# A change to a kernel

A Trainium2 kernel in raw Bass for eight cores. Each change is traced through the code before it is run; then its result is given, and at the end why.

## The inputs

From the reference program:

~~~python
kernel_name = 'mk_hybrid_d1_jaxref_r8_e373a1'
~~~

The reference program's inputs, by name, type and shape, before any split over the cores:

~~~text
L0_attn_a_x: float32 [2, 1024, 128]
L0_attn_a_W_q: float32 [128, 1024]
L0_attn_a_W_k: float32 [128, 1024]
L0_attn_a_W_v: float32 [128, 1024]
L0_attn_a_content_bias: float32 [16, 64]
L0_attn_a_relative_bias: float32 [16, 64]
L0_attn_a_W_rel: float32 [64, 64]
L0_attn_a_b_rel: float32 [64]
L0_attn_a_W_o: float32 [1024, 128]
L0_attn_a_b_o: float32 [128]
L0_attn_b_w_qkv: float32 [128, 384]
L0_attn_b_b_qkv: float32 [384]
L0_attn_b_w_out: float32 [128, 128]
L0_attn_b_b_out: float32 [128]
L0_ffn_W_r: float32 [128, 128]
L0_ffn_W_k: float32 [128, 128]
L0_ffn_W_v: float32 [128, 128]
L0_ffn_mu_r: float32 [128]
L0_ffn_mu_k: float32 [128]
~~~

## The kernel

This version passes the check below. Parts that the changes do not touch are left out, as marked.

~~~python
from contextlib import ExitStack
import numpy as np
import concourse.bass as bass
from concourse import mybir
P = 128
E = 128
NB, NT = 2, 1024
CORES = 8
QUARTERS = CORES // NB
OWN = NT // QUARTERS
NQ = OWN + 1
BLK = NT // P
H, D = 16, 64
NP_ = H // 2
# ... lines 15 to 24 left out
HH = H // HALVES
# ... lines 26 to 37 left out
UNIT_SLOTS = [(0, 4), (3, 2), (0, 3)]
KEY_BLOCKS = [1, 2, 3, 4, 5, 0, 6, 7]
KEY_POS = [(0, 3), (3, 2), (5, 3)]
KEY_SLOTS = [(0, 3), (3, 2), (0, 3)]
# ... lines 42 to 51 left out
QSEL = 3
# ... lines 53 to 65 left out
REST = [("bo", E), ("bout", E), ("wr_t", E), ("wk_t", E), ("wv2_t", E), ("mu", 2), ("wqkv", 3 * E), ("wq_swap", E),
        ("bkv", 2 * E), ("bq", 2), ("rot_cos", BLK * DB), ("rot_sin", BLK * DB), ("wout", NP_ * E),
        ("cos_q", NQ), ("sin_q", NQ), ("keep", BLK), ("has_prev", 1), ("in_quad", QUADS)]
# ... lines 69 to 89 left out
def layouts(i):
# ... lines 91 to 100 left out
    whole = {
# ... lines 102 to 110 left out
        "wout": w_out,
# ... lines 112 to 117 left out
    for core in range(CORES):
# ... lines 119 to 122 left out
        at = order[FIRST_Q:FIRST_Q + NQ]
# ... lines 124 to 133 left out
def need(eng, semaphore, n):
    if n > 0:
        eng.wait_ge(semaphore, n)
def program(nc, ins, out_dram, xn_dram, rel_dram, rotated_dram):
    ctx = ExitStack()
    with ctx:
# ... lines 140 to 143 left out
        def sems(text):
            return [sem(name) for name in text.split()]
        ps = ctx.enter_context(nc.psum_tensor("ps", [P, 8, 512], F32))
# ... lines 147 to 156 left out
        R = {n: rest_in[:, s] for n, s in rest_at.items()}
        wout = R["wout"].rearrange("p (g e) -> p g e", e=E)
# ... lines 159 to 175 left out
        xw = sb("xw", [P, NC * NW * E + 2 * (NQ - OWN) * NP_])
        xwin = xw[:, 0:NC * NW * E].rearrange("p (c w e) -> p c w e", c=NC, w=NW)
        qt = sb("qt", [P, 2, CH])
        kt = sb("kt", [P, 2, 2, CK])
# ... lines 180 to 182 left out
        arena = sb("arena", [P, 2 * 2 * BLK * NQ])
# ... lines 184 to 200 left out
        kbuf = sb("kbuf", [P, 2 * SLOTS * E + NT])
        kf, kneg = (kbuf[:, k * SLOTS * E:(k + 1) * SLOTS * E].rearrange("p (k e) -> p k e", e=E) for k in range(2))
        kT = kbuf[:, 2 * SLOTS * E:]
        g_rel = kbuf[:, 0:RELW]
        c_rel = kbuf[:, RELW:2 * RELW]
        cd_rel = kbuf[0:D, 2 * RELW:3 * RELW]
        relkey = kbuf[:, 3 * RELW:3 * RELW + 2 * DELTAS]
        late = sb("late", [P, 2 * SLOTS * E + 2 * BLK * E])
        k_turn = late[:, 0:2 * SLOTS * E].rearrange("p (a t) -> p a t", a=2)
        rk = late[:, 2 * SLOTS * E:2 * SLOTS * E + BLK * E].rearrange("p (k e) -> p k e", e=E)
        v_tok = late[:, 2 * SLOTS * E + BLK * E:].rearrange("p (k e) -> p k e", e=E)
        mq = xw[:, 0:QUADS * NQ].rearrange("p (i t) -> p i t", t=NQ)
        rqx = xw[:, QUADS * NQ:QUADS * NQ + NP_ * NQ].rearrange("p (g t) -> p g t", g=NP_)
        rm_flat = rm[:].rearrange("p k a w h -> p (k a w h)")
        EARLY_POS = KEY_POS[0][1]
        LATE_POS = BLK - EARLY_POS
        r_early = rm_flat[:, 0:EARLY_SLOTS * ROWG * NQ].rearrange("p (k h t) -> p k h t", k=EARLY_SLOTS, h=ROWG)
        r_late = arena[:, 0:LATE_SLOTS * ROWG * NQ].rearrange("p (k h t) -> p k h t", k=LATE_SLOTS, h=ROWG)
        FEATS = ROWG * DB * DB
        pt_flat = pt[:].rearrange("p g t -> p (g t)")
        wf_of = lambda v, n: v.rearrange("p (h k a d) -> p h k a d", h=ROWG, k=n, a=DB)
        wf_early = [wf_of(pt_flat[:, i * EARLY_POS * FEATS:(i + 1) * EARLY_POS * FEATS], EARLY_POS) for i in range(QUADS - 1)]
        after_early = (QUADS - 1) * EARLY_POS * FEATS
        after_ring = LATE_SLOTS * ROWG * NQ
        wf_late = [wf_of(pt_flat[:, after_early:after_early + LATE_POS * FEATS], LATE_POS)]
        wf_late += [wf_of(arena[:, after_ring + i * LATE_POS * FEATS:after_ring + (i + 1) * LATE_POS * FEATS], LATE_POS) for i in range(QUADS - 2)]
        wf_late += [wf_of(wvo[:].rearrange("p h e -> p (h e)"), BLK)]
        z_early = band[:, 0:(NP_ // 2) * NQ].rearrange("p (g t) -> p g t", t=NQ)
        sm_flat, pr_flat = (t[:].rearrange("p a k h w -> p (a k h w)") for t in (sm, pr))
        q_neg = sm_flat[:, 0:2 * NQ].rearrange("p (a t) -> p a t", a=2)
        q_rot = sm_flat[:, 2 * NQ:3 * NQ]
        q_elu = pr_flat[:, 0:2 * NQ].rearrange("p (a t) -> p a t", a=2)
        qt_flat = qt[:].rearrange("p a t -> p (a t)")
# ... lines 234 to 242 stand in the diff
        kt_bufs = [kt[:, b] for b in range(2)] + [late[:, b * 2 * CK:(b + 1) * 2 * CK].rearrange("p (a t) -> p a t", a=2) for b in range(2)]
        qt_bufs = [qt[:, b] for b in range(2)] + [late[:, 4 * CK:4 * CK + CH], fx[:].rearrange("p k t -> p (k t)")[:, BLK * (1 + P) - CH:]]
        x_loaded = [sem(f"x_loaded{half}") for half in range(2)]
        wq_t_loaded = [sem(f"wq_t_loaded{half}") for half in range(2)]
        ident_loaded, fold_loaded, band_loaded, mask_loaded, value_loaded, rest_loaded = sems(
            "ident_loaded fold_loaded band_loaded mask_loaded value_loaded rest_loaded")
        kt_cleared = sem("kt_cleared")
        cleared, weights_ready, residual_ready = sems("cleared weights_ready residual_ready")
        idle_zeroed = sem("idle_zeroed")
        st0, mv0, lnv0, rstd0, xt_ps, xt_ev, xt_halo = sems("st0 mv0 lnv0 rstd0 xt_ps xt_ev xt_halo")
        xn0 = [sem(f"xn0_{half}") for half in range(2)]
        guard_stored, xn_stored = sems("guard_stored xn_stored")
        win_in = [sem(f"win_in{c}") for c in range(NC)]
        relkey_ps, relkey_ev, cd_ready, g_ps, g_ev, c_ps, c_ev, r_ps, r_ev = sems(
            "relkey_ps relkey_ev cd_ready g_ps g_ev c_ps c_ev r_ps r_ev")
        REL_PARTS = [(0, 0, 2), (0, 2, 4), (1, 0, 4)]
        rel_stored = [sem(f"rel_stored{g}") for g in range(len(REL_PARTS))]
        rm_in = [sem(f"rm_in{g}") for g in range(len(REL_PARTS))]
        rel_stored_late = sem("rel_stored_late")
        rm_in_late = [sem(f"rm_in_late{half}") for half in range(HALVES)]
        rm_dve, rm_pool = sems("rm_dve rm_pool")
        wvo_ps, wvo_ev = sems("wvo_ps wvo_ev")
        (q_ps, q_ev, k_ps, k_ev, s_ps, s_added, mx_done, sub_done, exp_done, sum_done, rec_done, norm_done, pt_ps, pt_ev,
         pv_ps, ze_ev, zo_ev, y_ps, x1_done) = sems(
            "q_ps q_ev k_ps k_ev s_ps s_added mx_done sub_done exp_done sum_done rec_done norm_done pt_ps pt_ev "
            "pv_ps ze_ev zo_ev y_ps x1_done")
        (f_st, f_mv, f_ln, f_rstd, f_xh, f_tps, f_tev, f_prevd, f_mixd, f_kps, f_rps, f_relu, f_sq, f_abs, f_exp, f_l1, f_ls, f_sig,
         f_vps, f_gate, f_out, f_back) = sems(
            "f_st f_mv f_ln f_rstd f_xh f_tps f_tev f_prevd f_mixd f_kps f_rps f_relu f_sq f_abs f_exp f_l1 f_ls f_sig f_vps f_gate f_out "
            "f_back")
        (b_st, b_mv, b_ln, b_rstd, b_xh, b_tps, b_tev, b_kps, b_vps, b_k, b_min, b_v, b_exp, b_elu, b_kt, b_t2, b_rot,
         key_kept) = sems(
# ... lines 275 to 282 stand in the diff
        flat = lambda v: v.rearrange("p k e -> p (k e)")
        blocks = lambda v: v.rearrange("p (k e) -> p k e", e=E)
        def unit_rows(u):
            first, n = UNITS[u]
            slot, whole = UNIT_SLOTS[u]
            return first, n, slice(slot + whole - n, slot + whole), slice(first * P, (first + n) * P)
        def unit_blocks(u):
            first, n = UNITS[u]
            return [0, 6, 7] if u == 2 else list(range(first, first + n))
        def unit_all(u):
            slot, n = UNIT_SLOTS[u]
            return n, slice(slot, slot + n)
        def key_rows(u):
            pos, n = KEY_POS[u]
            slot = KEY_SLOTS[u][0]
            return pos, n, slice(slot, slot + n)
        GATE_BANK, KEY_BANK, MID_BANK = (3, 0, 0), (4, 3, 3), (3, 3, 3)
        K_BANK, V_BANK = ((4, 0), (0, 0), (0, 0)), ((3, 0), (0, 2), (3, 0))
        def part(bank, k, n):
            return ps[:, bank, k * P:(k + n) * P]
        def gate_bank(u, k, n):
            return part(GATE_BANK[u], k, n)
        def key_bank(u, k, n):
            return part(KEY_BANK[u], k, n)
        def mid_bank(u, k, n):
            return part(MID_BANK[u], k, n)
        def k_bank(u, k, n):
            return part(K_BANK[u][0], K_BANK[u][1] + k, n)
        def v_bank(u, k, n):
            return part(V_BANK[u][0], V_BANK[u][1] + k, n)
        STEPS = [(k, 0) for k in range(CB)] + [(k, 1) for k in range(CB)]
        NS = len(STEPS)
        WINS = P // SUB // 2
        def step_view(c, v, par):
            if c == 0:
                k, part = divmod(v, 2)
                first = k * P + part * WINS * SUB
# ... lines 320 to 329 left out
        ACT_BANK, Z_BANKS, OUT_BANK, QUERY_BANKS = 5, (2, 4), 3, (2, 7)
        x4 = ps[:, OUT_BANK, 0:QSEL * E].rearrange("p (k e) -> p k e", e=E)
# ... lines 332 to 360 left out
        def _(sp):
# ... lines 362 to 372 left out
            def store_rel(g):
                half, lo, hi = REL_PARTS[g]
                sp.wait_ge(r_ev, half * CB + hi)
                dst = rel_dram[half, lo * P:hi * P, :].rearrange("(k p) w -> p k w", p=P)
                sp.dma_start(dst, rel_sb[:, lo:hi, half, :]).then_inc(rel_stored[g], 16)
            def load_windows(half, lo, hi, signal):
                for j in range(P // SUB):
                    src = bass.AP(tensor=rel_dram.tensor, offset=(half * NT + lo * P + j * SUB) * HALFW,
                                  ap=[[HALFW - HH, SUB], [P * HALFW, hi - lo], [1, WIN * HH]])
                    sp.dma_start(rm[j * SUB:(j + 1) * SUB, lo:hi, half].rearrange("p k w h -> p k (w h)"), src).then_inc(signal, 16)
# ... lines 383 to 413 left out
            for r in range(ROWG):
                by_quad = bass.AP(tensor=rotated_dram.tensor, offset=r * DB * NQ, ap=[[ROWG * DB * NQ, QUADS], [NQ, DB], [1, NQ]])
# ... lines 416 to 418 left out
            for pair in range(NP_):
                src = rotated_dram[pair * 2 * DB:(pair + 1) * 2 * DB, :].unsqueeze(1).broadcast_to([2 * DB, DB, NQ])
                sp.dma_start(rqx[:, pair, :], src).then_inc(rot_in, 16)
# ... lines 422 to 425 left out
        def _(pool):
            g = nc.gpsimd
            for view in (relkey, fx[:, 0, 0:1]):
                g.memset(view, 0.0).then_inc(cleared, 1)
            for view in (ones[:], one[:]):
                g.memset(view, 1.0).then_inc(cleared, 1)
            def prepare_weights():
                g.wait_ge(rest_loaded, 16)
                g.tensor_scalar(mu_rest[:], R["mu"], -1.0, 1.0, ALU.mult, ALU.add).then_inc(weights_ready, 1)
                g.wait_ge(weights_ready, 1)
                for k, w in enumerate((R["wr_t"], R["wk_t"])):
                    g.tensor_scalar(mixed_w[:, k, 0, :], w, R["mu"][:, k:k + 1], None, ALU.mult)
                    ins_ = g.tensor_scalar(mixed_w[:, k, 1, :], w, mu_rest[:, k:k + 1], None, ALU.mult)
# ... lines 439 to 441 left out
                g.tensor_tensor(x_tok[:], x_tok[:], R["bo"].unsqueeze(1).broadcast_to([P, BLK, E]), ALU.add).then_inc(residual_ready, 1)
            def add_mask(k, half):
                v = rm[:, k, half]
                g.tensor_tensor(v, v, mask[:, k, :].unsqueeze(2).broadcast_to(list(v.shape)), ALU.add).then_inc(rm_pool, 1)
# ... lines 446 to 449 left out
            def norm(n):
                v = pr[:, n % 2].rearrange("p k h w -> p (k h) w")
                g.wait_ge(rec_done, n + 1)
                g.tensor_tensor(v, v, rtot[:, n % 2].unsqueeze(2).broadcast_to([P, CB * 2, WIN]), ALU.mult).then_inc(norm_done, 1)
            def residual_first():
                n = UNITS[0][1]
                g.wait_ge(f_gate, 1)
                g.tensor_tensor(x_tok[:, 0:n, :], f_e[:, 0:n], x1[:, 0:n], ALU.add).then_inc(f_out, 1)
            def rotation(u):
                pos, n, at = key_rows(u)
                g.wait_ge(b_elu, u + 1)
                need(g, b_rot, u)
# ... lines 462 to 465 left out
                g.tensor_tensor(t1, src, table(rot_cos[:, pos:pos + n, :], DB), ALU.mult)
                for odd in range(2):
                    ins_ = g.tensor_tensor(t2[:, :, :, odd::2], src[:, :, :, 1 - odd::2],
                                           table(rot_sin[:, pos:pos + n, odd::2], DB // 2), ALU.mult)
                ins_.then_inc(b_t2, 1)
                g.wait_ge(b_t2, u + 1)
                g.tensor_tensor(rk[:, pos:pos + n].rearrange("p k (h d) -> p k h d", d=DB), t1, t2, ALU.add).then_inc(b_rot, 1)
            def features(dst, quad, pos, n, signal):
                for r in range(ROWG):
                    head = r * QUADS + quad
                    at = slice(head * DB, (head + 1) * DB)
                    ins_ = g.tensor_tensor(dst[:, r],
                                           rk[:, pos:pos + n, at].unsqueeze(3).broadcast_to([P, n, DB, DB]),
                                           v_tok[:, pos:pos + n, at].unsqueeze(2).broadcast_to([P, n, DB, DB]), ALU.mult)
                ins_.then_inc(signal, 1)
            def early_features(i):
                features(wf_early[i], EARLY_QUADS[i], 0, EARLY_POS, wf_first)
            def late_features(quad, pos, n):
                at = pos - (EARLY_POS if quad in EARLY_QUADS else 0)
                features(wf_late[quad][:, :, at:at + n], quad, pos, n, wf_next)
            def bias_rows():
                g.wait_ge(f_out, 1)
                g.tensor_tensor(xq, x_tok[:, 0:QSEL, :], R["bout"].unsqueeze(1).broadcast_to([P, QSEL, E]), ALU.add).then_inc(xq_biased, 1)
            def turn_queries():
                g.wait_ge(qp_swap, 1)
                g.tensor_scalar(q_neg[:, 1, :], q_elu[:, 1, :], 0.0, None, ALU.min).then_inc(qp_neg, 1)
                g.tensor_scalar(q_elu[:, 1, :], q_elu[:, 1, :], 0.0, None, ALU.max).then_inc(qp_turn, 1)
                g.wait_ge(qp_turn, 1)
                g.wait_ge(qp_exp, 2)
                g.tensor_tensor(q_elu[:, 1, :], q_elu[:, 1, :], q_neg[:, 1, :], ALU.add).then_inc(qp_turn, 1)
                g.wait_ge(qp_turn, 2)
                g.wait_ge(qp_elu, 1)
                g.tensor_tensor(q_rot, q_elu[:, 0, :], R["cos_q"], ALU.mult)
                g.tensor_tensor(q_turn, q_elu[:, 1, :], R["sin_q"], ALU.mult).then_inc(qp_turn, 1)
                g.wait_ge(qp_turn, 3)
                g.tensor_tensor(q_rot, q_rot, q_turn, ALU.add).then_inc(qp_rot, 1)
            def gather(pair):
                quad, slot = divmod(pair, 2)
                g.wait_ge(z_ev, 2 * (2 + quad) + slot + 1)
                if quad in EARLY_QUADS[:2]:
                    g.tensor_tensor(z_sb[:, slot, :], z_sb[:, slot, :], z_early[:, pair - 2, :], ALU.add).then_inc(z_whole, 1)
# ... lines 507 to 512 stand in the diff
                ins_ = g.tensor_scalar(xn[:, k, :], x_tok[:, k, :], mv[:, k, 0:1], rstd[:, k:k + 1], ALU.subtract, ALU.mult)
            ins_.then_inc(xn0[1], 1)
            g.wait_ge(xn0[1], 1)
            for b in range(2, 4):
                g.memset(kt_bufs[b][D:P, 0, :], 0.0).then_inc(kt_cleared, 1)
                g.memset(kt_bufs[b][0:D, 1, :], 0.0).then_inc(kt_cleared, 1)
            g.wait_ge(kt_cleared, 4)
            g.wait_ge(mask_loaded, 16)
            g.wait_ge(rm_in[0], 64)
            add_mask(1, 0)
            g.wait_ge(rm_in[1], 64)
            add_mask(3, 0)
            for c in range(NC):
                for p in range(NP_ + 1):
                    if p < NP_:
                        sub_max(c * NP_ + p)
                    if (c, p) == (0, 2):
                        g.wait_ge(rm_in[2], 64)
                        add_mask(1, 1)
                    if (c, p) == (0, 3):
                        add_mask(3, 1)
                    if p >= 1:
                        norm(c * NP_ + p - 1)
                    if (c, p) == (1, 4):
                        residual_first()
                if c == 0:
                    prepare_weights()
                    for half in range(HALVES):
                        g.wait_ge(rm_in_late[half], 64)
                        for k in range(CB, BLK):
                            add_mask(k, half)
                    g.wait_ge(rm_pool, CB + HALVES * CB)
                    g.wait_ge(rm_dve, CB)
                    g.memset(idle_late, 0.0).then_inc(idle_zeroed, 1)
            rotation(0)
            turn_queries()
            g.wait_ge(b_v, 1)
            g.wait_ge(b_rot, 1)
            g.wait_ge(pv_ps, NC * NS)
            for i in range(len(EARLY_QUADS)):
# ... lines 553 to 559 stand in the diff
            late_features(0, *KEY_POS[1])
            rotation(2)
            g.wait_ge(b_v, 3)
            g.wait_ge(b_rot, 3)
            g.wait_ge(x1_done, 4)
            late_features(0, *KEY_POS[2])
            late_features(1, EARLY_POS, LATE_POS)
            g.wait_ge(rot_in, 16 * NP_)
            gather(0)
            gather(1)
            late_features(2, EARLY_POS, LATE_POS)
# ... lines 571 to 578 stand in the diff
            def stay_warm(idle, n, bank):
                for _ in range(n):
                    t.matmul(ps[:, bank, :], idle[:, 0:P], idle, start=True, stop=True)
            t.wait_ge(idle_zeroed, 1)
            stay_warm(idle_early, WARM_START[0], 7)
            t.wait_ge(fold_loaded, 16)
            t.matmul(ps[:, 2, 0:DELTAS], fold[0:D, fold_at["w_rel"]], fold[0:D, fold_at["enc"]], start=True, stop=True).then_inc(relkey_ps, 1)
            stay_warm(idle_early, WARM_START[1], 7)
            def constant_rows():
                t.wait_ge(cleared, CLEARED)
                t.wait_ge(cd_ready, 1)
                for half in range(HALVES):
                    mm = t.matmul(ps[:, half, 0:HALFW], ones[:], cd_rel[:, half * HALFW:(half + 1) * HALFW], start=True, stop=True)
                mm.then_inc(c_ps, 1)
            def folded_keys(half):
                t.wait_ge(wq_t_loaded[half], 16)
                for g in range(HH // 2):
                    col = g * 2 * DELTAS
                    mm = t.matmul(ps[:, 3 + half, col:col + 2 * DELTAS], wq_t[:, half * HH // 2 + g, :], relkey, start=True, stop=True)
                mm.then_inc(g_ps, 1)
            def turn_rows(half):
                t.wait_ge(xn0[half], 1)
                for k in range(CB):
                    mm = t.transpose(ps[:, 6 + half, k * P:(k + 1) * P], xn[:, half * CB + k, :], ident[:])
                mm.then_inc(xt_ps, 1)
            def relative_half(k, half, bank):
                return t.matmul(ps[:, bank, 0:HALFW], xT[:, HALO + k * P:HALO + (k + 1) * P],
                                g_rel[:, half * HALFW:(half + 1) * HALFW], start=True, stop=True)
            def relative(k):
                relative_half(k, 0, R_LATE[k])
                relative_half(k, 1, R_LATE[k] + 1).then_inc(r_ps, 1)
            t.wait_ge(ident_loaded, 16)
            turn_rows(0)
            t.wait_ge(relkey_ev, 1)
# ... lines 613 to 627 left out
            def proj(c, p):
                n = c * NP_ + p
                need(t, q_ev, n)
                t.matmul(ps[:, 0, :], wq[:, p * P:(p + 1) * P], xT[:, HALO + c * CH:HALO + (c + 1) * CH], start=True, stop=True).then_inc(q_ps, 1)
                need(t, k_ev, n - 1 if n < AHEAD[0] else n)
# ... lines 633 to 636 left out
            def scores(c, p):
# ... lines 638 to 640 left out
                need(t, s_added, n - 1)
# ... lines 642 to 650 left out
            def turn_probs(c, p):
                n = c * NP_ + p
                t.wait_ge(norm_done, n + 1)
                need(t, pt_ev, n)
# ... lines 655 to 657 left out
            def value_weights(k):
                for g in range(HH // 2):
                    for par in range(2):
                        rows = slice(par * D, (par + 1) * D)
                        pair = k * HH // 2 + g
                        mm = t.matmul(ps[:, 3 + par, g * P:(g + 1) * P], wv_t[rows, pair, :], wo[rows, pair, :], start=True, stop=True)
                mm.then_inc(wvo_ps, 1)
            def weigh_values(c, v):
                n = c * NS + v
                evicted = n if (c, v) == (1, NS - 1) else n - 1
                need(t, ze_ev, evicted)
                need(t, zo_ev, evicted)
                k, part = divmod(v, 2) if c == 0 else STEPS[v]
                windows = range(part * WINS, (part + 1) * WINS) if c == 0 else range(P // SUB)
                pairs = slice(0, NP_) if c == 0 else slice(part * 4, part * 4 + 4)
# ... lines 673 to 687 left out
            def turn_in(u):
                first, n, at, _ = unit_rows(u)
                t.wait_ge(f_xh, u + 1)
                need(t, f_ls, u)
# ... lines 692 to 703 left out
            def key(u):
                first, n, at, _ = unit_rows(u)
                if u == 1:
                    t.wait_ge(r_dve, len(FOURTH))
# ... lines 708 to 731 left out
            def turn_mid(u):
# ... lines 733 to 735 left out
                need(t, f_gate, u + 1 if u else 0)
# ... lines 737 to 765 left out
            def project_query(k):
                t.wait_ge(b_tev, 1)
                w = (R["wqkv"][:, 0:E], R["wq_swap"])[k]
                t.matmul(ps[:, QUERY_BANKS[k], 0:NQ], w, x3[:, FIRST_Q:FIRST_Q + NQ], start=True, stop=True).then_inc(qp_ps, 1)
            def den(n):
# ... lines 771 to 775 left out
                bank = fourth_bank(n)
                users = [k for k in range(n) if fourth_bank(k) == bank]
                if users and users[-1] not in ALL_ACT:
                    t.wait_ge(r_dve, divided(users[-1]) + 1)
                need(t, ln_done, n)
                for r in range(ROWG):
                    rows = slice(r * P // ROWG, (r + 1) * P // ROWG)
                    mm = t.matmul(ps[:, ACT_BANK + r if r < ACT_ROWS else bank, 0:NQ], kT[rows, pos * P:(pos + 1) * P], mq[rows, quad, :],
                                  start=True, stop=True)
                    if r == (ACT_ROWS - 1 if n < STEPS_B - 1 else 1):
                        mm.then_inc(den_a, 1)
                mm.then_inc(den_d, 1)
            def z(n):
                phase = phase_of(n)
                first, end = PHASES[phase]
                if n in (0, EARLY) or weights_for(n) > weights_for(n - 1):
                    t.wait_ge(wf_first if n < EARLY else wf_next, weights_for(n))
                if n not in ALL_ACT and n < STEPS_B - 1:
                    t.wait_ge(r_dve, divided(n) + 1)
                t.wait_ge(r_act, n + 1)
                for pair in range(2):
                    if n == STEPS_B - 1 and pair:
                        t.wait_ge(r_dve, divided(n) + 1)
                        t.wait_ge(r_act, n + 2)
                    if n == first:
                        need(t, z_ev, 2 * phase - 1 + pair)
                    for h in range(2):
                        r = 2 * pair + h
                        mm = t.matmul(ps[h * D:(h + 1) * D, Z_BANKS[pair], 0:NQ], feature_weights(n, r), recips(n)[:, r, :],
                                      start=(n == first), stop=(n == end - 1))
                    if n == end - 1:
                        mm.then_inc(z_ps, 1)
            def residual():
                t.wait_ge(b_v, len(UNITS))
# ... lines 810 to 824 stand in the diff
            BEHIND = {1: turn_in, 2: gate_key, 3: value}
            t.wait_ge(band_loaded, 16)
            t.wait_ge(r_ev, CB)
            t.wait_ge(xt_ev, 2)
            t.wait_ge(xt_halo, 2)
            proj(0, 0)
            t.wait_ge(r_ev, HALVES * CB)
            for p in range(1, AHEAD[0]):
                proj(0, p)
            for c in range(NC):
                for p in range(NP_):
                    scores(c, p)
                    if c == 0 and p in (3, 4):
                        t.wait_ge(value_loaded, 16)
                        need(t, wvo_ev, 2 * (p - 3))
                        value_weights(p - 3)
                    if p + AHEAD[c] < NP_:
                        proj(c, p + AHEAD[c])
                    if c == 0 and p == NP_ - 3:
                        proj(1, 0)
                    if c == 0 and p == NP_ - 1:
                        proj(1, 1)
                    if p >= 2:
                        if c == 1 and p == 2:
                            t.wait_ge(x1_done, 2)
                            t.wait_ge(rest_loaded, 16)
                        if c == 1 and p == NP_ - 1:
                            t.wait_ge(win_in[c], 32)
                            t.wait_ge(pt_ev, c * NP_ + NP_ // 2)
                            t.wait_ge(k_ev, NC * NP_)
                            weigh_values(c, 0)
                        turn_probs(c, p - 2)
                    if c == 1 and p in BEHIND:
                        BEHIND[p](0)
# ... lines 859 to 913 left out
            t.wait_ge(r_dve, 4)
# ... lines 915 to 924 left out
            z(0)
            value(1)
            den(6)
            turn_in(2)
            z(1)
            gate_mixed(2)
            turn_mid(1)
            z(2)
            key_mixed(2)
            project(1)
            value(2)
            den(7)
            z(3)
            turn_keys(1)
            den(8)
            z(4)
            z(5)
            turn_mid(2)
            den(9)
            project(2)
            z(6)
            z(7)
            den(10)
            turn_keys(2)
            z(8)
            residual()
            den(11)
            z(9)
            OUT_AFTER = {PHASE_ENDS[2 + quad] + after + k: 2 * quad + k for quad, after in ((0, 3), (1, 4), (2, 4)) for k in range(2)}
            for n in range(EARLY + 1, STEPS_B):
                if n + 2 < STEPS_B:
                    den(n + 2)
                z(n)
                if n in OUT_AFTER:
# ... lines 959 to 964 stand in the diff
            t.transpose(ps[:, 6, 0:P], xh4[:, 0, :], ident[:])
            for k in range(1, QSEL):
                mm = t.transpose(ps[:, 1, k * P:(k + 1) * P], xh4[:, k, :], ident[:])
            mm.then_inc(f_tps, 1)
            stay_warm(idle_late, WARM_END[2], 5)
            t.wait_ge(f_back, LAST)
            t.wait_ge(f_tev, LAST)
            t.wait_ge(weights_ready, 2)
            for back in range(2):
                mm = t.matmul(ps[:, 2, 0:OWN], mixed_w[:, 1, back, :], fx4[:, P - back:P - back + OWN], start=(back == 0), stop=(back == 1))
            mm.then_inc(f_kps, 1)
            for k in range(OWN // P):
                for back in range(2):
                    at = (k + 1) * P - back
                    mm = t.matmul(ps[:, 0, k * P:(k + 1) * P], fx4[:, at:at + P], mixed_w[:, 0, back, :], start=(back == 0), stop=(back == 1))
            mm.then_inc(f_rps, 1)
            stay_warm(idle_late, WARM_END[3], 5)
            t.wait_ge(f_sq, LAST)
            for k in range(OWN // P):
                mm = t.matmul(ps[:, 4, k * P:(k + 1) * P], k4[:, k, :], R["wv2_t"], start=True, stop=True)
            mm.then_inc(f_vps, 1)
        @block.scalar
        def _(act):
            a = nc.scalar
            a.preload_act_table_set("natural_log_exp_and_others")
            def keep_relkey():
                a.wait_ge(fold_loaded, 16)
                a.wait_ge(cleared, CLEARED)
                a.wait_ge(relkey_ps, 1)
                for h in range(2):
                    rows = slice(h * D, (h + 1) * D)
                    ins_ = a.activation(relkey[rows, h * DELTAS:(h + 1) * DELTAS], ps[rows, 2, 0:DELTAS], ACT.Identity,
                                        bias=fold[rows, fold_at["brel"]])
                ins_.then_inc(relkey_ev, 1)
# ... lines 999 to 1022 left out
            def evac_proj(c, p):
                n = c * NP_ + p
                buf = p % AHEAD[c]
                if n >= AHEAD[0]:
                    a.wait_ge(q_ps, n + 1)
                    need(a, s_ps, p - AHEAD[0] + 1 if c == 0 else n - 1 if p >= 2 else AHEAD[0] + p + 1)
# ... lines 1029 to 1034 left out
            def exp_s(c, p):
                n = c * NP_ + p
                a.wait_ge(sub_done, n + 1)
                need(a, pt_ps, n - 1)
# ... lines 1039 to 1046 left out
            def evac_even(c, v):
                a.wait_ge(pv_ps, c * NS + v + 1)
                need(a, y_ps, 2 * c)
# ... lines 1050 to 1153 left out
            def log(n):
                if n in ALL_ACT:
                    a.wait_ge(den_d, n + 1)
                    a.activation(recips(n)[:, ACT_ROWS, :], ps[:, fourth_bank(n), 0:NQ], ACT.Ln)
                else:
                    a.wait_ge(den_a, n + 1)
                a.activation(recips(n)[:, 0:ACT_ROWS, :], ps[:, ACT_BANK:ACT_BANK + ACT_ROWS, 0:NQ], ACT.Ln).then_inc(ln_done, 1)
            def inverse(n):
                v = recips(n)[:, 0:ROWG if n in ALL_ACT else ACT_ROWS, :]
                a.wait_ge(ln_done, n + 1)
                a.activation(v, v, ACT.Exp, scale=-1.0).then_inc(r_act, 1)
            def copy_sums(phase):
                for slot in range(2):
                    a.wait_ge(z_ps, 2 * phase + slot + 1)
                    if phase < 2:
                        dst = z_early[:, 2 * phase + slot, :]
                    else:
                        need(a, g_done, 2 * (phase - 3) + slot + 1)
                        dst = z_sb[:, slot, :]
                    a.copy(dst, ps[:, Z_BANKS[slot], 0:NQ]).then_inc(z_ev, 1)
# ... lines 1174 to 1181 left out
            a.activation(q_elu[:, 1, :], ps[:, QUERY_BANKS[1], 0:NQ], ACT.Identity, bias=R["bq"][:, 1:2]).then_inc(qp_swap, 1)
# ... lines 1183 to 1236 left out
            def last_step(rows, seen, step):
                v = recips(STEPS_B - 1)[:, rows, :]
                a.wait_ge(*seen)
                a.activation(v, ps[:, ACT_BANK + rows.start:ACT_BANK + rows.stop, 0:NQ], ACT.Ln).then_inc(ln_done, 1)
                a.wait_ge(ln_done, step)
                a.activation(v, v, ACT.Exp, scale=-1.0).then_inc(r_act, 1)
            last_step(slice(0, 2), (den_a, STEPS_B), STEPS_B)
            last_step(slice(2, ACT_ROWS), (den_d, STEPS_B), STEPS_B + 1)
            a.wait_ge(f_mv, LAST)
            a.activation(lnv[:, 0:QSEL], mv[:, 0:QSEL, 1], ACT.Ln, bias=eps[:, 0:1]).then_inc(f_ln, 1)
            a.wait_ge(f_ln, LAST)
            a.activation(rstd[:, 0:QSEL], lnv[:, 0:QSEL], ACT.Exp, scale=-0.5).then_inc(f_rstd, 1)
            a.preload_act_table_set("sigmoid_and_others")
            a.wait_ge(f_tps, LAST)
            a.copy(fx4[:, P:], ps[:, 1, P:QSEL * P]).then_inc(f_tev, 1)
# ... lines 1252 to 1255 left out
        def _(dve):
# ... lines 1257 to 1259 left out
            d.memset(kt[D:P, :, 0, :], 0.0).then_inc(cleared, 1)
            d.memset(kt[0:D, :, 1, :], 0.0).then_inc(cleared, 1)
# ... lines 1262 to 1271 left out
            def normalise_first():
                d.wait_ge(rstd0, 1)
                for k in range(CB):
                    ins_ = d.tensor_scalar(xn[:, k, :], x_tok[:, k, :], mv[:, k, 0:1], rstd[:, k:k + 1], ALU.subtract, ALU.mult)
                ins_.then_inc(xn0[0], 1)
            def evac_relative_half(k, half):
                d.wait_ge(r_ps, half * CB + k + 1)
                d.tensor_tensor(rel_sb[:, k, half], ps[:, R_BANKS[half][k], 0:HALFW], c_rel[:, half * HALFW:(half + 1) * HALFW],
                                ALU.add).then_inc(r_ev, 1)
            def evac_relative(k):
                bank = R_LATE[k]
                d.wait_ge(r_ps, HALVES * CB + k - CB + 1)
                d.tensor_tensor(rel_sb[:, k], ps[:, bank:bank + 2, 0:HALFW], c_rel.rearrange("p (a w) -> p a w", a=HALVES),
                                ALU.add).then_inc(r_ev, 1)
            def add_mask(k, half):
                v = rm[:, k, half]
                d.tensor_tensor(v, v, mask[:, k, :].unsqueeze(2).broadcast_to(list(v.shape)), ALU.add).then_inc(rm_dve, 1)
# ... lines 1289 to 1293 left out
            d.tensor_tensor(cd_rel.rearrange("p (a d h) -> p a d h", a=HALVES, h=HH),
                            relkey[0:D, 0:DELTAS].unsqueeze(1).unsqueeze(3).broadcast_to(shape),
                            fold[0:D, fold_at["rb_t"]].rearrange("p (a h) -> p a h", a=HALVES).unsqueeze(2).broadcast_to(shape),
                            ALU.mult).then_inc(cd_ready, 1)
# ... lines 1298 to 1304 left out
            def evac_query(p):
                d.wait_ge(q_ps, p + 1)
                d.tensor_scalar(qt_bufs[p], ps[:, 0, :], cb_pair[:, p:p + 1], None, ALU.add).then_inc(q_ev, 1)
# ... lines 1308 to 1315 left out
            def add_relative(c, p):
                n = c * NP_ + p
                d.wait_ge(s_ps, n + 1)
                need(d, exp_done, n - 1)
# ... lines 1320 to 1325 left out
                d.tensor_tensor(sm[:, p % 2], ps[:, 5 + p % 2, :].rearrange("p (k h w) -> p k h w", h=2, w=WIN),
                                rm[:, c * CB:(c + 1) * CB, 2 * p // HH, :, 2 * p % HH:2 * p % HH + 2].rearrange("p k w h -> p k h w"),
                                ALU.add).then_inc(s_added, 1)
                d.wait_ge(s_added, n + 1)
                d.tensor_reduce(mx[:, p % 2, :], sm[:, p % 2].rearrange("p k h w -> p (k h) w"), AX.X, ALU.max).then_inc(mx_done, 1)
            def total(c, p):
                n = c * NP_ + p
                d.wait_ge(exp_done, n + 1)
                d.tensor_reduce(tot[:, p % 2, :], pr[:, p % 2].rearrange("p k h w -> p (k h) w"), AX.X, ALU.add).then_inc(sum_done, 1)
                d.wait_ge(sum_done, n + 1)
                need(d, norm_done, n - 1)
                d.reciprocal(rtot[:, p % 2, :], tot[:, p % 2, :]).then_inc(rec_done, 1)
            def evac_odd(c, v):
                d.wait_ge(pv_ps, c * NS + v + 1)
                need(d, y_ps, 2 * c)
                d.tensor_copy(step_view(c, v, 1), step_bank(c, v, 1)).then_inc(zo_ev, 1)
            X1_OF = [(0, 2), (2, 3), (3, 4)]
            def first_sum(u):
# ... lines 1344 to 1349 left out
                for k, half in enumerate(range(*X1_OF[u])):
                    d.wait_ge(y_ps, half + 1)
                    d.tensor_tensor(x1[:, at.start + 2 * k:at.start + 2 * k + 2], blocks(ps[:, Y_BANKS[half // 2][half % 2], 0:2 * P]),
                                    x_tok[:, 2 * half:2 * half + 2, :], ALU.add).then_inc(x1_done, 1)
# ... lines 1354 to 1363 left out
            def normalise(u, col, n, slot, src, mv_s, rstd_s, xh_s):
                d.wait_ge(mv_s, u + 1)
                d.wait_ge(rstd_s, u + 1)
                for k in range(n):
                    ins_ = d.tensor_scalar(xh[:, slot + k, :], src(k), mv[:, col + k, 0:1], rstd[:, col + k:col + k + 1],
                                           ALU.subtract, ALU.mult)
# ... lines 1370 to 1373 left out
            def previous(u):
                first, n = UNITS[u]
                lo = max(first, 1)
                d.wait_ge(f_tev, u + 1)
                ins_ = d.tensor_tensor(fx[:, lo:first + n, 0], fx[:, lo - 1:first + n - 1, P], R["keep"][:, lo:first + n], ALU.mult)
# ... lines 1379 to 1381 left out
            def mix(u):
# ... lines 1383 to 1387 left out
                need(d, f_kps, u)
                for k in range(2):
                    d.tensor_scalar(blocks(f_prev[:, k, 0:n * P]), back, mu_rest[:, k:k + 1], None, ALU.mult).then_inc(f_prevd, 1)
                for k in range(2):
                    d.wait_ge(f_prevd, 2 * u + k + 1)
                    d.scalar_tensor_tensor(blocks(f_mix[:, k, 0:n * P]), now, R["mu"][:, k:k + 1], blocks(f_prev[:, k, 0:n * P]),
                                           ALU.mult, ALU.add).then_inc(f_mixd, 1)
# ... lines 1395 to 1402 left out
            def gate(u):
# ... lines 1404 to 1406 left out
                d.tensor_tensor(f_e[:, at], blocks(key_bank(u, 0, n)), f_e[:, at], ALU.mult).then_inc(f_gate, 1)
                if u:
                    d.wait_ge(f_gate, u + 1)
                    d.tensor_tensor(ffn_out(u), f_e[:, at], x1[:, at], ALU.add).then_inc(f_out, 1)
            def square_relu(dst, keys, n):
# ... lines 1412 to 1414 left out
                d.tensor_tensor(dst, dst, dst, ALU.mult).then_inc(f_sq, 1)
# ... lines 1416 to 1422 left out
            def shift_mid():
                d.wait_ge(b_mv, 1)
                d.wait_ge(b_rstd, 1)
                d.scalar_tensor_tensor(shift[:], mv[:, 0:CB, 0], -1.0, rstd[:, 0:CB], ALU.mult, ALU.mult).then_inc(shifted, 1)
            wide_bias = lambda k, n: R["bkv"][:, k * E:(k + 1) * E].unsqueeze(1).broadcast_to([P, n, E])
            def add_bias(u):
# ... lines 1429 to 1432 left out
                need(d, b_t2, min(u, 1))
                d.tensor_tensor(kf[:, at], blocks(k_bank(u, 0, n)), wide_bias(0, n), ALU.add).then_inc(b_k, 1)
                d.wait_ge(b_k, u + 1)
                d.tensor_scalar(kneg[:, at], kf[:, at], 0.0, None, ALU.min).then_inc(b_min, 1)
            def value_bias(u):
                pos, n, _ = key_rows(u)
                d.wait_ge(b_vps, u + 1)
                d.tensor_tensor(v_tok[:, pos:pos + n, :], blocks(v_bank(u, 0, n)), wide_bias(1, n), ALU.add).then_inc(b_v, 1)
            def elu_one(u):
                at = key_rows(u)[2]
                d.wait_ge(b_exp, u + 1)
                d.scalar_tensor_tensor(kf[:, at], kf[:, at], 0.0, kneg[:, at], ALU.max, ALU.add).then_inc(b_elu, 1)
            def split_query():
                for dst, bound, signal in ((q_neg, ALU.min, qp_neg), (q_elu, ALU.max, qp_pos)):
                    d.wait_ge(qp_ps, 1)
                    d.tensor_scalar(dst[:, 0, :], ps[:, QUERY_BANKS[0], 0:NQ], R["bq"][:, 0:1], 0.0, ALU.add, bound).then_inc(signal, 1)
            def mask_queries():
                d.wait_ge(qp_pos, 1)
                d.wait_ge(qp_exp, 1)
                d.tensor_tensor(q_elu[:, 0, :], q_elu[:, 0, :], q_neg[:, 0, :], ALU.add).then_inc(qp_elu, 1)
                d.wait_ge(qp_elu, 1)
                for quad in QUERY_TURN:
                    d.tensor_scalar(mq[:, quad, :], q_elu[:, 0, :], R["in_quad"][:, quad:quad + 1], None, ALU.mult).then_inc(mq_done, 1)
            def divide(n):
                d.wait_ge(den_d, n + 1)
                d.reciprocal(recips(n)[:, ACT_ROWS, :], ps[:, fourth_bank(n), 0:NQ]).then_inc(r_dve, 1)
# ... lines 1459 to 1500 left out
            evac_odd(1, 5)
            divide(0)
            divide(1)
            evac_odd(1, 6)
            divide(2)
            divide(3)
            first_sum(1)
            evac_odd(1, 7)
            norm_first(1)
            divide(4)
            mix(1)
            divide(5)
            log_sigmoid(1)
            first_sum(2)
            norm_first(2)
            gate(1)
            stats_mid(1)
            previous(2)
            norm_mid(1)
            divide(6)
            log_sigmoid(2)
            add_bias(1)
            value_bias(1)
            gate(2)
            elu_one(1)
            stats_mid(2)
            norm_mid(2)
            divide(9)
            add_bias(2)
            value_bias(2)
            elu_one(2)
            for n in range(EARLY + 1, STEPS_B):
                divide(n)
            for pair in range(NP_ - 2, NP_):
                slot = pair % 2
                d.wait_ge(z_ps, 2 * (len(PHASES) - 1) + slot + 1)
# ... lines 1537 to 1543 stand in the diff
            d.wait_ge(f_st, LAST)
            for k in range(QSEL):
                ins_ = d.bn_aggr(mv[:, k, :], stat[:, k, :])
            ins_.then_inc(f_mv, 1)
            d.wait_ge(f_mv, LAST)
            d.wait_ge(f_rstd, LAST)
            for k in range(QSEL):
                ins_ = d.tensor_scalar(xh4[:, k, :], x4[:, k, :], mv[:, k, 0:1], rstd[:, k:k + 1], ALU.subtract, ALU.mult)
            ins_.then_inc(f_xh, 1)
            d.wait_ge(f_tps, LAST)
            d.tensor_scalar(fx4[:, P - 1:P], ps[:, 6, P - 1:P], R["has_prev"], None, ALU.mult).then_inc(f_back, 1)
            own = slice(0, OWN // P)
            square_relu(flat(k4[:, own]), ps[:, 2, 0:OWN], LAST)
            d.wait_ge(f_sig, LAST)
            d.wait_ge(f_vps, LAST)
            d.tensor_tensor(s4[:, own], blocks(ps[:, 4, 0:OWN]), e4[:, own], ALU.mult).then_inc(f_gate, 1)
            d.wait_ge(f_gate, LAST)
            d.tensor_tensor(out_sb, s4[:, own], x4[:, 1:], ALU.add).then_inc(f_out, 1)
def kernel(**inputs):
    import concourse.bacc as bacc
    from concourse.bass_utils import run_bass_kernel_spmd
    nc = bacc.Bacc("TRN2", target_bir_lowering=False, num_devices=1)
    maps = layouts(inputs)
    ins = {k[3:]: nc.dram_tensor(k, v.shape, mybir.dt.from_np(v.dtype), kind="ExternalInput").ap() for k, v in maps[0].items()}
    out = nc.dram_tensor("out", [P, OWN // P, E], F32, kind="ExternalOutput").ap()
    xn = nc.dram_tensor("normalised", [NT + 2 * HALO, E], F32, kind="Internal").ap()
    rel = nc.dram_tensor("relative", [HALVES, NT, HALFW], F32, kind="Internal").ap()
    rotated = nc.dram_tensor("rotated", [P, NQ], F32, kind="Internal").ap()
    program(nc, ins, out, xn, rel, rotated)
    r = run_bass_kernel_spmd(nc, maps, core_ids=list(range(CORES)))
    parts = [np.asarray(r.results[c]["out"]).transpose(1, 0, 2).reshape(OWN, E) for c in range(CORES)]
    return np.concatenate(parts, 0).reshape(NB, NT, E)
~~~

## The check

Each version is built for the chip and then run in the instruction-level simulator with its race detector on. The run must end, and the outputs must be finite and agree with the reference within bounds. A version can fail by a data race, a semaphore race, a deadlock, NaN or inf, wrong values, a read of memory that it has not written, or a refusal by the build. The simulator fills memory that was never written with NaN and refuses most reads of bytes that still belong to an earlier tile.

## Change 1, to the kernel above

~~~diff
--- before.py
+++ after.py
@@ -234,9 +234,11 @@
         q_turn = qt_flat[:, 0:NQ]
         kt_flat = kt[:].rearrange("p a b t -> p (a b t)")
         z_sb = kt_flat[:, 0:2 * NQ].rearrange("p (s t) -> p s t", s=2)
-        g_pad = kt_flat[:, 2 * NQ:2 * NQ + 2 * QSEL * P].rearrange("p (s t) -> p s t", s=2)
-        g_sb = g_pad[:, :, P - 1:]
-        xq = kt_flat[:, 2 * NQ + 2 * QSEL * P:2 * NQ + 2 * QSEL * P + QSEL * E].rearrange("p (k e) -> p k e", e=E)
+        g_sb = kt_flat[:, 2 * NQ:4 * NQ].rearrange("p (s t) -> p s t", s=2)
+        last_row, xq_flat, extra, extra_part = (kt_flat[:, 4 * NQ + lo:4 * NQ + hi] for lo, hi in (
+            (0, P), (P, P + QSEL * E), (P + QSEL * E, P + QSEL * E + E), (P + QSEL * E + E, P + QSEL * E + 2 * E)))
+        xq = xq_flat.rearrange("p (k e) -> p k e", e=E)
+        g_extra = kt_flat[:, 4 * NQ + P + QSEL * E + 2 * E:4 * NQ + P + QSEL * E + 2 * E + NP_]
         xh4, k4, e4, s4 = (fbuf[:, k * CH:k * CH + QSEL * E].rearrange("p (k e) -> p k e", e=E) for k in range(1, 5))
         fx4 = fbuf[:, 5 * CH:5 * CH + QSEL * E]
         out_sb = fbuf[:, 6 * CH:6 * CH + OWN].rearrange("p (k e) -> p k e", e=E)
@@ -275,8 +277,10 @@
             "b_st b_mv b_ln b_rstd b_xh b_tps b_tev b_kps b_vps b_k b_min b_v b_exp b_elu b_kt b_t2 b_rot key_kept")
         (xq_biased, qp_ps, qp_neg, qp_exp, qp_pos, qp_swap, qp_elu, qp_turn, qp_rot, mq_done, rot_stored, rot_in) = sems(
             "xq_biased qp_ps qp_neg qp_exp qp_pos qp_swap qp_elu qp_turn qp_rot mq_done rot_stored rot_in")
-        (wf_first, wf_next, den_a, den_d, ln_done, r_act, r_dve, z_ps, z_ev, z_whole, g_done, g_last, o_ps) = sems(
-            "wf_first wf_next den_a den_d ln_done r_act r_dve z_ps z_ev z_whole g_done g_last o_ps")
+        (wf_first, wf_next, den_a, den_d, ln_done, r_act, r_dve, z_ps, z_ev, z_whole, g_done, g_last, o_ps,
+         extra_kept, extra_scaled, extra_added, extra_whole) = sems(
+            "wf_first wf_next den_a den_d ln_done r_act r_dve z_ps z_ev z_whole g_done g_last o_ps "
+            "extra_kept extra_scaled extra_added extra_whole")
         out_stored, shifted = sems("out_stored shifted")
         LAST = len(UNITS) + 1
         CLEARED = 6
@@ -507,6 +511,16 @@
                     g.wait_ge(z_whole, pair - 1)
                 need(g, o_ps, pair - 1)
                 g.tensor_tensor(g_sb[:, slot, :], z_sb[:, slot, :], rqx[:, pair, :], ALU.mult).then_inc(g_done, 1)
+                g.wait_ge(g_done, pair + 1)
+                g.tensor_copy(g_extra[:, pair:pair + 1], g_sb[:, slot, 0:1]).then_inc(extra_kept, 1)
+            def extra_rows(pair):
+                g.wait_ge(extra_kept, pair + 1)
+                part = extra_part if pair else extra
+                need(g, extra_added, pair - 1)
+                g.tensor_scalar(part, wout[:, pair, :], g_extra[:, pair:pair + 1], None, ALU.mult).then_inc(extra_scaled, 1)
+                g.wait_ge(extra_scaled, pair + 1)
+                if pair:
+                    g.tensor_tensor(extra, extra, extra_part, ALU.add).then_inc(extra_added, 1)
             g.wait_ge(rstd0, 2)
             g.wait_ge(mv0, 2)
             for k in range(CB, BLK):
@@ -553,7 +567,8 @@
                 early_features(i)
             bias_rows()
             g.wait_ge(s_added, NC * NP_)
-            g.memset(g_pad[:, :, 0:P - 1], 0.0).then_inc(cleared, 1)
+            g.memset(last_row[:, 0:P - 1], 0.0).then_inc(cleared, 1)
+            g.memset(last_row[:, P - 1:], 1.0).then_inc(cleared, 1)
             rotation(1)
             g.wait_ge(b_v, 2)
             g.wait_ge(b_rot, 2)
@@ -571,8 +586,12 @@
             gather(2)
             gather(3)
             late_features(3, 0, BLK)
+            for pair in range(4):
+                extra_rows(pair)
             gather(4)
             gather(5)
+            extra_rows(4)
+            extra_rows(5)
         @block.tensor
         def _(pe):
             t = nc.tensor
@@ -810,15 +829,17 @@
                 t.wait_ge(xq_biased, 1)
                 t.matmul(ps[:, OUT_BANK, 0:QSEL * E], ident[:], xq.rearrange("p k e -> p (k e)"), start=True, stop=False)
             def output(pair):
-                t.wait_ge(cleared, CLEARED + 1)
                 if pair < NP_ - 2:
                     t.wait_ge(g_done, pair + 1)
                 else:
                     t.wait_ge(g_last, pair - NP_ + 3)
-                for k in range(QSEL):
-                    mm = t.matmul(x4[:, k, :], g_pad[:, pair % 2, k * P:(k + 1) * P], wout[:, pair, :], start=False,
-                                  stop=(pair == NP_ - 1 and k == QSEL - 1))
+                for k in range(1, QSEL):
+                    mm = t.matmul(x4[:, k, :], g_sb[:, pair % 2, 1 + (k - 1) * P:1 + k * P], wout[:, pair, :], start=False, stop=False)
                 mm.then_inc(o_ps, 1)
+            def output_extra():
+                t.wait_ge(cleared, CLEARED + 2)
+                t.wait_ge(extra_whole, 2)
+                t.matmul(x4[:, 0, :], last_row, extra, start=False, stop=True).then_inc(o_ps, 1)
             def gate_key(u):
                 gate(u)
                 key(u)
@@ -959,6 +980,7 @@
                     output(OUT_AFTER[n])
             output(NP_ - 2)
             output(NP_ - 1)
+            output_extra()
             t.wait_ge(idle_zeroed, 2)
             stay_warm(idle_late, WARM_END[0] + WARM_END[1], 5)
             t.wait_ge(f_xh, LAST)
@@ -1537,7 +1559,12 @@
                 d.wait_ge(o_ps, NP_ - 2)
                 d.wait_ge(rot_in, 16 * NP_)
                 d.tensor_tensor(g_sb[:, slot, :], ps[:, Z_BANKS[slot], 0:NQ], rqx[:, pair, :], ALU.mult).then_inc(g_last, 1)
-            d.wait_ge(o_ps, NP_)
+            d.wait_ge(extra_added, NP_ - 3)
+            for pair in range(NP_ - 2, NP_):
+                d.wait_ge(g_last, pair - NP_ + 3)
+                need(d, extra_whole, pair - NP_ + 2)
+                d.scalar_tensor_tensor(extra, wout[:, pair, :], g_sb[:, pair % 2, 0:1], extra, ALU.mult, ALU.add).then_inc(extra_whole, 1)
+            d.wait_ge(o_ps, NP_ + 1)
             for k in range(QSEL):
                 ins_ = d.bn_stats(stat[:, k, :], x4[:, k, :])
             ins_.then_inc(f_st, 1)
~~~

### Trace

1. The diff in order.
 - Views in `kt_flat`: `g_pad` goes; `g_sb`, `last_row`, `xq`, `extra`, `extra_part` and `g_extra` are placed.
 - Four semaphores are added: `extra_kept`, `extra_scaled`, `extra_added`, `extra_whole`.
 - Pool `gather` gains a copy of `g_sb[:, slot, 0:1]` into `g_extra`; `extra_rows` is added.
 - Pool: the pad memset becomes two memsets of `last_row`.
 - Pool: `extra_rows(0..3)` before `gather(4)`, and `extra_rows(4)`, `extra_rows(5)` at the end.
 - PE: `output` does k = 1, 2 only, and loses its `cleared` wait; `output_extra` is added and called after `output(7)`.
 - DVE: two `scalar_tensor_tensor` into `extra`, then `o_ps` wait `NP_ + 1`.

2. Offsets. OWN = 256, NQ = 257, QSEL = 3, NP_ = 8. `z_sb` is 0..514, `g_sb` 514..1028, `last_row` 1028..1156, `xq` 1156..1540, `extra` 1540..1668, `extra_part` 1668..1796, `g_extra` 1796..1804. They are disjoint. The old end was 514 + 768 + 384 = 1666. `kt` has 4·CK columns, and the line defining CK is left out. One key row must cover a chunk of CB·P = 512 tokens (`BLK` is 8, in two chunks), so 4·CK is at least 2048 and 1804 fits.

3. Does the moved `xq` overwrite a key buffer still in use? `bias_rows` follows `g.wait_ge(pv_ps, NC * NS)` on Pool. The PE issues the last value weighting after its score matmuls, and the Trainium skill's page on TensorE says that matmuls complete in program order. All reads of `kt` by scores are therefore over. The `last_row` memsets come later still, after `s_added` reaches 16. This placement closes.

4. Is the algebra kept? Formerly block 0 of the padded slot had 127 zero columns and then g[0], so only output row 127 received `g[:, 0]` times `wout`. Now `last_row` is 0 in columns 0..126 and 1 in column 127, so row 127 receives the partition sum of `extra`, where `extra` is the sum over pairs of `wout[:, pair, :] * g[:, 0]`. The order of additions differs by rounding only. Block k = 1 takes g columns 1..128, as the old columns 128..255 did; k = 2 takes 129..256. Values agree.

5. PSUM accumulation. `residual` writes `OUT_BANK`, columns 0:384, with `start=True`, setting the bits for block 0 too. `output_extra` uses `start=False` and adds. No other `start=True` targets bank 3 between them in the final printed phase, and the former code needed the same. Eight outputs give `o_ps` = 8, the extra gives 9, and DVE waits for 9 before `bn_stats`. The counts match.

6. `cleared`. Pool's two views and two ones give 4, and the two DVE `kt` memsets give 6 = CLEARED. The new memsets give 7 and 8, and `output_extra` waits for 8. Earlier waits at 6 sit behind a monotone count whose two extra increments come much later. Removing the wait from `output` loses nothing, since it no longer reads a pad.

7. Pool's sum chain. Pair 0: the wait for `extra_kept` 1, a product into `extra`, `extra_scaled` 1. Pair 1: a product into `extra_part`, a wait for 2, an add, `extra_added` 1. Pair 2: `need(g, extra_added, 1)` holds before `extra_part` is rewritten. Pair 5: the wait for 4, then `extra_added` reaches 5 = `NP_ - 3`. DVE waits for 5, adds pair 6 after `g_last` 1 and pair 7 after `g_last` 2 and `extra_whole` 1, then reaches `extra_whole` 2. PE waits for 2 before reading `extra`. Each read-after-write has a wait.

8. Operands. The `[P, 1]` multiplier is fp32 in SBUF for both engines, and every new Pool operand is in SBUF. `scalar_tensor_tensor` takes two SBUF tensors from partition 0 in one quadrant. `wout` arrives with the rest load, which Pool awaits in `prepare_weights`. `g_extra` column pair is written by `gather(pair)` before `extra_rows(pair)`.

9. Could it hang? `gather(4)` needs `o_ps` 3, which PE produces without any extra semaphore. `output_extra` needs DVE's `extra_whole`, which needs Pool's `extra_added` 5 and `g_last` 2. DVE waits on `o_ps` 9 only afterwards. No cycle appears.

10. The new copy reads `g_sb`; who overwrites it next? For pairs 0..3, the next writer of the slot is Pool's own `gather(pair + 2)`. `gather(pair + 1)` stands between the copy and the rewrite and waits for `g_done` at pair + 2, which a Pool product issued after the copy raises, so the read precedes the write. For example, copy(2) reads slot 0, then `gather(3)`, then `gather(4)` writes slot 0.

11. For pairs 4 and 5 the next writer is DVE: `d.tensor_tensor(g_sb[:, slot, :], ps[...], rqx[:, pair, :], ALU.mult)` with pair 6 in slot 0 and pair 7 in slot 1. Its waits are `z_ps`, `o_ps` at `NP_ - 2` = 6, and `rot_in`. Copy(4) stands before `gather(5)` in Pool's stream. `output(5)` waits for `g_done` 6 and raises `o_ps` to 6, so copy(4) is covered by Pool's per-core order.

12. Copy(5) is different. It is issued after `g.wait_ge(g_done, 6)`, that is, after the increment that releases `output(5)`. Then `o_ps` = 6 shows that PE has read slot 1, but says nothing about Pool's copy of `g_sb[:, 1, 0:1]`. Does `z_ps` carry it? The last phase needs `wf_next`, whose Pool increments are before `gather(4)`, plus ACT and DVE signals. `copy_sums` needs `g_done` at most 4 for phase 4, and DVE evacuates the last phase itself. The signals Pool raises at or after copy(5) are `extra_kept` 6, `extra_scaled` and `extra_added`. DVE's first wait on any of those is `d.wait_ge(extra_added, NP_ - 3)`, which stands after the loop that has already written both slots.

13. Could a left-out line order them? Those semaphores are new in this change, and every use is in the diff: none of `extra_kept` 6, `extra_scaled` or `extra_added` is awaited by PE, ACT or DVE before the pair 7 write. The read of column 0 of slot 1 by Pool and its write by DVE have no path between them. If the write came first, column 6's contribution would be pair 7's value. In time the copy is likely earlier, since the last `z` work follows, but that is only timing.

14. Weighing. Layout, algebra, counts and PSUM accumulation hold. The one fault is the unordered pair copy(5) on Pool against the pair 7 write on DVE, a write-after-read race on `g_sb[:, 1, 0]`. Values would probably be right, so a race report is the forecast. The remaining doubt is whether the detector reports a pair that the simulated timing keeps far apart.

Verdict before the run: it fails with a data race (chance of passing: 20 in 100).

### Result

The version failed with a data race.

~~~text
RaceCondition: Single-core race (core 0)
WRITE(kt) without proper synchronization with prior op READ(kt) which is Pool instruction #145, but this WRITE is only synchronized with Pool instructions through #144.
Prior Instruction I-374 :  PL TensorCopy wait:S[g_done]>=6 out=[dt.float32@kt_set+1801:[[2176, 128], [1, 1]]] in=[dt.float32@kt_set+771:[[2176, 128], [1, 1]]]  update:S[extra_kept]++1
Current Instruction I-2841 : DVE TensorTensor wait:S[rot_in]>=128 out=[dt.float32@kt_set+771:[[2176, 128], [1, 257]]] in=[dt.float32@ps_set+2048:[[4096, 128], [1, 257]], dt.float32@xw_set+2827:[[4112, 128], [1, 257]]] op=AluOpType.mult  update:S[g_last]++1
~~~

## Trying a fix

Step 12 found it. Pool instruction #145 is I-374, copy(5), reading column 771 (514 + 257). DVE's I-2841 is the pair 7 write, ordered only through #144, which raises `g_done` to 6. DVE must await `extra_kept` 6 before that write.

~~~diff
--- before.py
+++ after.py
@@ -1558,4 +1558,5 @@
                 d.wait_ge(z_ps, 2 * (len(PHASES) - 1) + slot + 1)
                 d.wait_ge(o_ps, NP_ - 2)
+                d.wait_ge(extra_kept, pair - 1)
                 d.wait_ge(rot_in, 16 * NP_)
                 d.tensor_tensor(g_sb[:, slot, :], ps[:, Z_BANKS[slot], 0:NQ], rqx[:, pair, :], ALU.mult).then_inc(g_last, 1)
~~~

The pair 6 write now waits for `extra_kept` 5 and the pair 7 write for 6, so both copies have finished reading their slots. Copy(5) needs only `g_done` 6, which `o_ps` 6 already requires, so no cycle arises. The sixth increment follows the five counted by the first wait in Pool's stream. No space is added. The remaining risk is a later fault in the summed row or its accumulation, which the race may have hidden. Chance of passing: 89 in 100.

The patched version passed the check.

The run confirms that awaiting copy(5) orders the pair 7 write, and that the race hid no further fault that this check finds; the patched version was not run on a chip. The wait for `extra_kept` 5 adds nothing that `o_ps` 6 did not give for copy(4), as step 11 shows. The wait for 6 is the cure. The patch gives up only the freedom of the pair 7 product to start before copy(5) ends.

## Why change 1 failed

A slot may be rewritten only after every reader of it has finished, and a count proves only the work that stands before its increment. The Trainium skill's architecture overview gives the ground: engines run independently, and unsynchronised access to one memory is a real hazard. Before the change PE's `output` was the slot's only reader, so `o_ps` covered it.

On a chip a late copy would put pair 7's column 0 into `g_extra` for pair 5, so row 127 of block 0 would be wrong. Whether the timing ever allows that is not run.

The trace in hindsight. Step 12 decided it, and step 11's cover of copy(4) holds. The message's row of 2176 columns holds the 1804 that step 2 needed, though step 2 had to infer the size of `kt`, because the line that defines `CK` is left out. One slip: step 13 says "column 6's contribution", but the copy writes `g_extra[:, 5:6]`, column 5. Step 14's doubt about whether the detector would report a pair far apart in time is settled: it did. The patched version passed, which agrees with step 14 that layout, algebra, counts and PSUM accumulation hold.

To carry over. When a change adds a second reader of a reused slot on another engine, check that something orders the slot's next writer after that reader too, especially where the read is issued after the increment that released the first reader.
